# A change to a kernel

A Trainium2 kernel in raw Bass. Each change is traced through the code before it is run; then its result is given, and at the end why.

## The inputs

From the reference program:

~~~python
kernel_name = 'mk_gnn_preln_d2_gnn_r8_9b3e1d'
~~~

The reference program's inputs, by name, type and shape:

~~~text
x: float32 [6250, 64]
src: int32 [206250]
dst: int32 [206250]
edge_attr_64: float32 [206250, 64]
edge_weight: float32 [206250]
node_vec: float32 [6250]
node_vec1: float32 [6250, 1]
node_vec1_n2: float32 [6250, 1]
L0_gnn_gate_w1: float32 [4, 64, 128]
L0_gnn_gate_w2: float32 [4, 1, 64]
L0_gnn_msg_w1: float32 [4, 128, 128]
L0_gnn_msg_w2: float32 [4, 64, 128]
L1_gnn_prob_w: float32 [1, 64]
L1_gnn_review_score_w: float32 [1, 64]
L1_gnn_review_w: float32 [64, 64]
~~~

## The kernel

This version passes the check below. Parts that the changes do not touch are left out, as marked.

~~~python
import concourse.bass as bass
import numpy as np
from concourse import mybir
from contextlib import ExitStack
F32, F32R, I32 = mybir.dt.float32, mybir.dt.float32r, mybir.dt.int32
ALU = mybir.AluOpType
ACT = mybir.ActivationFunctionType
AX = mybir.AxisListType
P = 128
N = 6250
D = 64
E = 206250
H = 4
# ... lines 14 to 16 left out
T = 4
COPIES = 2
B = T * P
NB = 4 * -(-E // (4 * B))
WIN0 = 32
WIN = 128
EP = NB * B
# ... lines 24 to 27 left out
NL = 3
CH = 7
# ... lines 30 to 35 left out
NQ = NB // 4
LAST_M = (NBW - 1) % 4
LIST = EP // P
RUN = 16 * P
RUN_BITS = 11
SORT_BITS = RUN_BITS + 7
# ... lines 42 to 44 left out
SORT_FROM = 10
assert P * RUN >= EP and RUN == 4 * B and NP <= 1 << FIELD
assert COPIES == 2 and NT % CH == 0 and NB >= 12 and NBW > NB - 4 and ROWS * W0 % (P * 5) == 0
def gnn(nc, x, src, dst, src_rows, dst_rows, dst_all, edge_attr, edge_weight, node_vec, node_vec1, node_vec1_n2,
        w1, gate_w2, msg_w2, prob_w, score_w, review_w, out):
    ctx = ExitStack()
    with ctx:
        def sb(name, shape, dt=F32):
            return ctx.enter_context(nc.sbuf_tensor(name, shape, dt))
        def pb(name, shape):
            return ctx.enter_context(nc.psum_tensor(name, shape, F32))
        def sem(name):
            return ctx.enter_context(nc.semaphore(name))
# ... lines 58 to 80 left out
        before = sb("before", [P, P])
# ... lines 82 to 89 left out
        signs = sb("signs", [P, 8])
# ... lines 91 to 113 left out
        earlier = near_offset[:, T * W0:T * W0 + T * P].rearrange("p (t e) -> p t e", t=T)
# ... lines 115 to 124 left out
        runs = [centered[:, :, :].rearrange("p t d -> p (t d)")[:, 0:RUN],
                table_sb[:, :, :].rearrange("p t d -> p (t d)")[:, 0:RUN]]
        key_signs = x_sb[:, :, :].rearrange("p t d -> p (t d)")[:, 0:LIST]
# ... lines 128 to 157 left out
        feat_quads = [parts_flat[0][:, at:at + 4 * T * D].rearrange("p (b t d) -> p b t d", b=4, d=D)
                      for at in (feat_at, feat_at + 4 * T * D, feat_at + 8 * T * D, 0)]
        assert feat_at + 12 * T * D <= 4 * CH * W0 and 4 * T * D <= 4 * WT
# ... lines 161 to 163 left out
        rows_sb = [work[:, k * B:(k + 1) * B] for k in range(8)]
        hot_four = [equal[j][:, :, :].bitcast(F32) for j in range(2)] + [dst_rows_sb[j][:, :, :].bitcast(F32) for j in range(2)]
        window_sums = [sb("window_sum", [WIN, W1])[:, :], parts_flat[0][0:WIN, 4 * WT + WIN:4 * WT + WIN + W1]]
        out_at = ZW + NB * T
        assert 4 * WT + WIN + W1 <= feat_at and 2 * CH * W0 <= out_at and ZW + NB * T + T * W0 + 2 * P <= src_at
        x_windows, out_rows = [[parts_flat[1][:, out_at + (2 * a + j) * D:out_at + (2 * a + j + 1) * D] for j in range(2)]
                               for a in range(2)]
        sum_T = parts_flat[1][0:D, out_at + 4 * D:out_at + 4 * D + WIN]
        ci_windows = [sb(f"ci_windows{j}", [WIN, 1]) for j in range(2)]
        carry_hot = parts_flat[0][:, 4 * WT:4 * WT + WIN]
        carry_at = sb("carry_at", [P, NQ])
        carry_from = beta_scaled[:, 0:NQ - 1]
        first_dst, near_dst = [beta_scaled[0:1, P + a * NB:P + (a + 1) * NB] for a in range(2)]
        inverse = sb("inverse", [P, CH, H])
        empty = sb("empty", [P, CH])
        shift = sb("shift", [P, NT])
# ... lines 180 to 192 stand in the diff
        dots_w_ps = ps_sum[:, 2 * WIN:2 * WIN + 2 * D].rearrange("p (a d) -> p a d", a=2)
        gates_ps = ps_alpha[:, 0:2 * T].rearrange("p (a t) -> p a t", a=2)
        feat_gate_ps = ps_sum[:, 0:T]
        alpha_turned = ps_alpha[:, 2 * P:3 * P].rearrange("p (t r) -> p t r", r=WIN0)[:, :, 0:H]
        loaded = sem("loaded")
        made = sem("made")
        zeroed = sem("zeroed")
        zeroed1 = sem("zeroed1")
# ... lines 201 to 239 left out
        gates_ready = sem("gates_ready")
        terms1_step = sem("terms1_step")
# ... lines 242 to 293 left out
        window_turned = sem("window_turned")
        sum_T_ready = sem("sum_T_ready")
        window_projected = sem("window_projected")
# ... lines 297 to 302 stand in the diff
        carry_ready = sem("carry_ready")
        carry_step = sem("carry_step")
        sums1_landed = sem("sums1_landed")
# ... lines 306 to 309 left out
        sort_step = sem("sort_step")
        sort_turned = sem("sort_turned")
        sort_moved = sem("sort_moved")
# ... lines 313 to 325 left out
        def wait(eng, s, value):
            if not (isinstance(value, int) and value <= 0):
                eng.wait_ge(s, value)
# ... lines 329 to 364 left out
        def last_m(quad):
            return LAST_M if isinstance(quad, int) and quad == NQ - 1 else 3
# ... lines 367 to 378 left out
        def wait_more(eng, s, value):
            if isinstance(value, int) and value <= 0:
                return
            for of, count in FAST_COUNTS:
                if of is s:
                    value = value + count
# ... lines 385 to 395 left out
        def project_bank(t, k):
            return (ps_hidden if t % 2 == 0 else ps_beta)[k]
        def column_bank(t):
            return (ps_T, ps_alpha)[t % 2]
# ... lines 400 to 424 stand in the diff
        assert SETTLE + 9 < NBW
        def fits(eng):
            eng.wait_ge(fits_ready, 1)
            return eng.value_load(fits_sb[0:1, 0:1], min_val=0, max_val=1)
        def window_start(eng, b):
            return eng.value_load(first_node[0:1, bass.ds(b, 1)], min_val=0, max_val=NP - WIN)
        block = ctx.enter_context(nc.Block())
        @block.sync
        def _(sp):
# ... lines 434 to 459 left out
            def load0_windows(b, quad, m):
# ... lines 461 to 464 left out
                first = sp.value_load(first_near[0:1, bass.ds(b, 1)], min_val=0, max_val=N)
                sp.dma_start(window[j][D:P, :].bitcast(F32),
                             window_table[bass.ds(first, WIN0)].rearrange("n a w -> (n a) w")).then_inc(window_in[j], 16)
# ... lines 468 to 475 left out
            for t in range(NT):
                j = t % 2
                for k, n in enumerate((B, HID - B)):
                    sp.wait_ge(high_ready, 2 * t + k + 1)
                    sp.dma_start(rows_of[:, t, k * B:k * B + n], high_row[j][k].bitcast(F32)).then_inc(high_out[j], 16)
# ... lines 481 to 511 left out
            def load_x_window(quad):
                first = window_start(sp, 4 * quad)
                odd = quad % 2
                sp.dma_start(x_windows[odd], x1_table[bass.ds(first, WIN), :]).then_inc(x_window_in[odd], 16)
                sp.dma_start(ci_windows[odd][:, :], node_vec1_n2.rearrange("p (t o) -> (p t) o", o=1)[bass.ds(first, WIN), :]
                             ).then_inc(x_window_in[odd], 16)
            def send_rows(quad):
                first = window_start(sp, 4 * quad)
                sp.wait_ge(out_ready, quad + 1)
# ... lines 521 to 616 left out
        def _(pool):
# ... lines 618 to 673 left out
            def add_rows(quad, m):
                first = pool.value_load(first_near[0:1, bass.ds(4 * quad + m, 1)], min_val=0, max_val=N)
# ... lines 676 to 773 left out
        def _(act):
# ... lines 775 to 947 left out
            def copy_sum1(b, j):
                wait_more(act, summed1_done, b + 1)
                if not (isinstance(b, int) and b < 2):
# ... lines 951 to 954 left out
            def edges1(b, half, j):
# ... lines 956 to 959 left out
                if not (isinstance(b, int) and b == 0):
                    copy_sum1(b - 1, 1 - j)
            def edges1_windows(b, quad, half, m, odd):
                act.wait_ge(dot_step, 4 * b + 4)
                wait(act, terms1_step, 4 * b)
                nc.scalar.activation(gates_ps.rearrange("p a t -> p (a t)"),
                                     dots[:, :, :].rearrange("p a t -> p (a t)"), ACT.Sigmoid).then_inc(gates_ready, 1)
                if m == 2 and quad >= 2:
                    copy_turned(quad - 2)
                if m == last_m(quad) and quad >= 1:
                    copy_window(quad - 1, 1 - odd)
            def copy_constants():
                act.wait_ge(ends_hot_ready, NBW)
                nc.scalar.activation(columns_ps, columns[:, 0:WIN], ACT.Copy).then_inc(constants_ready, 1)
                nc.scalar.activation(dots_w_ps.rearrange("p a d -> p (a d)"), dots_w[:, :, :].rearrange("p a d -> p (a d)"),
                                     ACT.Copy).then_inc(constants_ready, 1)
            def copy_window(quad, odd):
                act.wait_ge(summed1_done, 4 * quad + last_m(quad) + 1)
                wait(act, window_projected, quad - 1)
                nc.scalar.activation(window_sums[odd], ps_beta[odd][0:WIN, 0:W1], ACT.Copy).then_inc(window_copied, 1)
            def copy_turned(quad):
                act.wait_ge(window_turned, quad + 1)
                wait(act, window_projected, quad)
                nc.scalar.activation(sum_T, sum_turned, ACT.Copy).then_inc(sum_T_ready, 1)
            copy_constants()
            every_block(edges1_windows)
            copy_turned(NQ - 2)
            copy_window(NQ - 1, (NQ - 1) % 2)
            copy_turned(NQ - 1)
# ... lines 989 to 1019 left out
        def _(dve):
# ... lines 1021 to 1028 left out
            def norm(sqrts=1):
# ... lines 1030 to 1036 left out
                nc.vector.tensor_scalar(stat[:, 1, :], stat[:, 1, :], 1.0 / D, EPS, ALU.mult, ALU.add).then_inc(sqrt_in, 1)
# ... lines 1038 to 1052 left out
            def find_targets(b, j, keys, here, before_equal, before_target):
# ... lines 1054 to 1058 left out
                nc.vector.tensor_tensor(earlier[:, :, :], equal[j][:, :, :].bitcast(F32),
                                        before[:, :].unsqueeze(1).broadcast_to([P, T, P]), ALU.mult).then_inc(here, 1)
# ... lines 1061 to 1065 left out
                nc.vector.tensor_tensor(target[j][:, :], earlier_max[:, :], keys[j][:, :], ALU.max).then_inc(here, 1)
            def turn_ends(b, j):
                wait_more(dve, transposed, b + 1)
                wait_more(dve, hidden_done, NK * (b - 1))
                nc.vector.tensor_copy(ends_T[j][:, :], ps_T[:, :]).then_inc(ends_ready, 1)
# ... lines 1071 to 1099 left out
            halves = {}
# ... lines 1101 to 1261 left out
            def keep_rows(a, k):
                dve.wait_ge(rows_turned, 4 * a + k + 1)
                n = min(P, NB - k * P)
                kept = (src_all, attn_all)[a].rearrange("p (b t) -> p t b", t=T)[:, :, k * P:k * P + n]
# ... lines 1266 to 1302 left out
            def variance(c, again=0):
                dve.wait_ge(squared, CH * (again * NCH + c + 1))
                nc.vector.tensor_scalar(stat[:, 1, c * CH:(c + 1) * CH], stat[:, 1, c * CH:(c + 1) * CH], 1.0 / D ** 3, EPS,
                                        ALU.mult, ALU.add).then_inc(var_ready, 1)
            def weigh_chunk(c, again=0):
# ... lines 1308 to 1313 left out
                nc.vector.tensor_tensor(q[:, 1, :, 0:H * D].rearrange("p t (h d) -> p t h d", h=H),
                                        q[:, 0, :, 0:H * D].rearrange("p t (h d) -> p t h d", h=H),
                                        inverse[:, :, :].unsqueeze(3).broadcast_to([P, CH, H, D]), ALU.mult).then_inc(part_free, 1)
            def shift_chunk(c, again=0):
                at = slice(c * CH, (c + 1) * CH)
                dve.wait_ge(rooted, again * NCH + c + 1)
                link(nc.vector.reciprocal(stat[:, 3, at], stat[:, 2, at]))
                nc.vector.scalar_tensor_tensor(out=shift[:, at], in0=stat[:, 0, at], scalar=-1.0 / D, in1=stat[:, 3, at],
                                               op0=ALU.mult, op1=ALU.mult).then_inc(shift_ready, 1)
# ... lines 1323 to 1335 left out
            def table_chunk(c, again=0):
                dve.wait_ge(normed, CH * (again * NCH + c + 1))
                nc.vector.tensor_tensor(table_sb[:, c * CH:(c + 1) * CH, 0:D], centered[:, c * CH:(c + 1) * CH, :],
                                        cj_sb[:, c * CH:(c + 1) * CH].unsqueeze(2).broadcast_to([P, CH, D]),
                                        ALU.mult).then_inc(table_ready, 1)
# ... lines 1341 to 1357 left out
            def edges1(b, half, j):
# ... lines 1359 to 1372 left out
                for a in range(2):
                    nc.vector.tensor_tensor(products[:, a, :, :], feat[j][:, :, :],
                                            dots_w[:, a, :].unsqueeze(1).broadcast_to([P, T, D]),
                                            ALU.mult).then_inc(dot_step, 1)
# ... lines 1377 to 1383 left out
                nc.vector.tensor_tensor(feat_gate[:, :], gates[:, 1, :], attn[j][:, :], ALU.mult).then_inc(terms1_step, 1)
                wait_more(dve, gathered1[j], 64 * (half + 1))
                if not (isinstance(b, int) and b < 2):
                    wait_more(dve, summed1_done, b - 1)
                nc.vector.tensor_tensor(terms1[j][:, :, 0:D], ends1[j][:, :, 0:D],
                                        gates[:, 0, :].unsqueeze(2).broadcast_to([P, T, D]), ALU.mult).then_inc(terms1_step, 1)
                wait_more(dve, terms1_step, 4 * b + 2)
                nc.vector.tensor_tensor(feat_gate[:, :].unsqueeze(2), feat_gate[:, :].unsqueeze(2),
                                        ends1[j][:, :, D:D + 1], ALU.mult).then_inc(terms1_step, 1)
# ... lines 1393 to 1419 stand in the diff
                    dve.wait_ge(lists_in, 32)
                    dve.wait_ge(out_set, 16)
                    dve.wait_ge(x1_stored, 16)
# ... lines 1423 to 1428 stand in the diff
                elif part == 1:
                    dve.wait_ge(key_step, 4)
                    nc.vector.scalar_tensor_tensor(out=both, in0=key_signs, scalar=0.0, in1=both, op0=ALU.max,
# ... lines 1432 to 1435 left out
                elif part == 2:
                    dve.wait_ge(key_step, 6)
                    nc.vector.tensor_scalar(both, both, KEY_ONE, None, ALU.bitwise_or).then_inc(key_step, 1)
                    nc.vector.tensor_scalar(key_signs, key_signs, 1.0, -1.0, ALU.min, ALU.max).then_inc(key_step, 1)
# ... lines 1440 to 1455 stand in the diff
                    nc.vector.tensor_copy(runs[1 - SORTED][:, i * B:(i + 1) * B].rearrange("p (c q) -> p c q", q=P),
                                          turn_banks[i % 2][:, :].rearrange("p (c q) -> p c q", q=P)[:, :, ::-1]).then_inc(sort_moved, 1)
            def add_mirrored(first):
                for i in range(first, first + 2):
                    dve.wait_ge(sort_turned, 4 * TURNS + 4 + i + 1)
                    ahead = RUN - (i + 1) * B
                    nc.vector.tensor_tensor(mirror_sums[:, i * B:(i + 1) * B], turn_banks[i % 2][:, :],
                                            runs[SORTED][:, ahead:ahead + B].rearrange("p (c e) -> p c e", e=P)[:, ::-1, ::-1],
                                            ALU.add).then_inc(sort_moved, 1)
            def settle_part(part):
                if part < 2:
                    dve.wait_ge(sort_moved, 4 * TURNS + 8)
                    nc.vector.tensor_reduce(out=reach[:, 5 + part:6 + part], in_=mirror_sums, axis=AX.X,
                                            op=(ALU.max, ALU.min)[part]).then_inc(mirror_step, 1)
                elif part == 2:
                    dve.wait_ge(mirror_step, 2)
                    nc.vector.tensor_scalar(reach[:, 5:7], reach[:, 5:7], 0.0, float(2 * WIN), ALU.not_equal,
                                            ALU.mult).then_inc(mirror_step, 1)
# ... lines 1474 to 1477 left out
                elif part == 6:
                    dve.wait_ge(reach_turned, 1)
                    nc.vector.tensor_reduce(out=reach[0:1, 7:8], in_=turn_banks[0][0:1, 0:P], axis=AX.X,
                                            op=ALU.max).then_inc(mirror_step, 1)
                elif part == 7:
                    dve.wait_ge(mirror_step, 4)
                    nc.vector.tensor_scalar(fits_sb[:, :], reach[0:1, 7:8], float(WIN - 1), None,
                                            ALU.is_le).then_inc(fits_ready, 1)
            def check_part(b):
                if SORT_FROM - 4 <= b < SORT_FROM:
                    key_part(b - SORT_FROM + 4)
                if b in HALVES:
                    sort_half(*HALVES[b])
                if b in MOVES:
                    move_rounds(*MOVES[b])
# ... lines 1493 to 1495 left out
                    add_mirrored(2 * (b - MIRROR - 3))
                if 0 <= b - SETTLE < 8:
                    settle_part(b - SETTLE)
            def edge_gates(b, quad, m):
                if m == 0:
                    dve.wait_ge(feat_in[quad % 4], 16 * (quad // 4 + 1))
                if isinstance(b, int) and b == 0:
                    dve.wait_ge(constants_ready, 2)
                wait(dve, dot_step, 4 * b)
                for a in range(2):
                    nc.vector.tensor_tensor(products[:, a, :, :], feat_quads[quad % 4][:, m, :, :],
                                            dots_w_ps[:, a, :].unsqueeze(1).broadcast_to([P, T, D]),
                                            ALU.mult).then_inc(dot_step, 1)
                wait(dve, gates_ready, b)
                for a in range(2):
                    dve.wait_ge(dot_step, 4 * b + 1 + a)
                    nc.vector.tensor_reduce(out=dots[:, a, :], in_=products[:, a, :, :], axis=AX.X,
                                            op=ALU.add).then_inc(dot_step, 1)
            def finish_rows(quad, half, odd):
                dve.wait_ge(window_projected, quad + 1)
                dve.wait_ge(x_window_in[odd], 32 * (half + 1))
                if not (isinstance(quad, int) and quad < 2):
                    dve.wait_ge(rows_out, 16 * (quad - 1))
                nc.vector.scalar_tensor_tensor(out=out_rows[odd], in0=sum_projected, scalar=ci_windows[odd][:, 0:1],
                                               in1=x_windows[odd], op0=ALU.mult, op1=ALU.add).then_inc(out_ready, 1)
            def match_carry(quad):
                dve.wait_ge(summed1_done, 4 * quad)
                nc.vector.tensor_scalar(carry_hot, columns_ps, carry_at[:, bass.ds(quad, 1)], None,
                                        ALU.is_equal).then_inc(carry_ready, 1)
            def edges1_windows(b, quad, half, m, odd):
                edge_gates(b, quad, m)
                if m == 1 and quad >= 3:
                    finish_rows(quad - 3, (quad - 3) // 2, 1 - odd)
                if m == last_m(quad) and quad >= 1:
                    match_carry(quad)
                if not first_four(b):
                    dve.wait_ge(summed1_done, b - 3)
                nc.vector.tensor_tensor(hot_four[m], columns_ps.unsqueeze(1).broadcast_to([P, T, WIN]),
                                        offset[:, bass.ds(b * T, T)].unsqueeze(2).broadcast_to([P, T, WIN]),
                                        ALU.is_equal).then_inc(hot_ready, 1)
                check_part(b)
                dve.wait_ge(gates_ready, b + 1)
                nc.vector.tensor_tensor(feat_gate_ps, gates_ps[:, 1, :], attn_all[:, b * T:(b + 1) * T], ALU.mult).then_inc(terms1_step, 1)
                dve.wait_ge(gathered1w[m], 64 * (quad + 1))
                nc.vector.tensor_tensor(terms1_windows[m][:, :, 0:D], ends1_windows[m][:, :, 0:D],
                                        gates_ps[:, 0, :].unsqueeze(2).broadcast_to([P, T, D]), ALU.mult).then_inc(terms1_step, 1)
                dve.wait_ge(terms1_step, 4 * b + 2)
                nc.vector.tensor_tensor(feat_gate_ps.unsqueeze(2), feat_gate_ps.unsqueeze(2),
                                        ends1_windows[m][:, :, D:D + 1], ALU.mult).then_inc(terms1_step, 1)
                dve.wait_ge(terms1_step, 4 * b + 3)
                nc.vector.tensor_tensor(terms1_windows[m][:, :, D:W1], feat_quads[quad % 4][:, m, :, :],
                                        feat_gate_ps.unsqueeze(2).broadcast_to([P, T, D]), ALU.mult).then_inc(terms1_step, 1)
            every_block(edges1_windows)
            finish_rows(NQ - 3, (NQ - 3) // 2, (NQ - 3) % 2)
            finish_rows(NQ - 2, (NQ - 2) // 2, (NQ - 2) % 2)
            finish_rows(NQ - 1, (NQ - 1) // 2, (NQ - 1) % 2)
            def add_copies(c):
                q = parts[c % 2]
                wait_more(dve, part_in1[c % 2], 64 * (c // 2 + 1))
                nc.vector.tensor_tensor(q[:, 0, :, 0:W1], q[:, 0, :, 0:W1], q[:, 1, :, 0:W1], ALU.add).then_inc(copies_added, 1)
# ... lines 1556 to 1559 left out
            def finish_chunk(c):
# ... lines 1561 to 1563 left out
                nc.vector.tensor_tensor(mean[:, :, :], q[:, 0, :, 0:D],
                                        ps_sum[:, 0:CH * D].rearrange("p (t d) -> p t d", t=CH), ALU.add).then_inc(mean_step, 1)
                wait_more(dve, mean_step, c + 1)
                nc.vector.tensor_tensor(mean[:, :, :], mean[:, :, :],
                                        ci_sb[:, c * CH:(c + 1) * CH].unsqueeze(2).broadcast_to([P, CH, D]),
                                        ALU.mult).then_inc(part_free, 1)
# ... lines 1570 to 1594 left out
        def _(pe):
            def transpose_ends(b, half, j):
                wait_more(pe, gathered[j], 128 * (half + 1))
                wait_more(pe, ends_ready, b)
                for t in range(T):
                    last = nc.tensor.transpose(ps_T[:, t * P:(t + 1) * P], ends[j][:, t, 0:2 * D], ident[:, :])
                last.then_inc(transposed, 1)
            def first_product(b, k, j):
                if k == 0:
                    wait_more(pe, ends_ready, b + 1)
                wait_more(pe, hidden_ready, NK * b + k + 1 - NL)
                nc.tensor.matmul(ps_hidden[k % NL][:, :], w1_sb[:, k * P:(k + 1) * P], ends_T[j][:, :],
                                 start=True, stop=True).then_inc(hidden_done, 1)
            def turn_far(b, quad, m):
                pe.wait_ge(gathered0[m], 64 * (quad + 1))
                wait(pe, ends_hot_ready, b)
                settle(pe)
                for t in range(T):
                    last = nc.tensor.transpose(ps_T[:, t * P:(t + 1) * P],
                                               ends[m][:, t, 0:2 * D], ident[:, :])
                last.then_inc(transposed, 1)
            def first_product_windows(b, k, half, j):
# ... lines 1617 to 1620 left out
                wait(pe, hidden_ready, NK * b + k + 1 - NL)
# ... lines 1622 to 1625 left out
            def second_product(b, k):
# ... lines 1627 to 1631 left out
                for t in range(T):
                    if k < 2:
                        o, w = ps_alpha[:, t * H + 2 * k:t * H + 2 * k + 2], gate_w2_sb[:, k, 2 * k:2 * k + 2]
                    else:
                        at = (t % 2) * H * D + (k - 2) * D
                        o, w = ps_beta[t // 2][:, at:at + D], msg_w2_sb[:, k - 2, :]
                    last = nc.tensor.matmul(o, hidden[k][:, t * P:(t + 1) * P], w, start=True, stop=True)
                last.then_inc(second_done, 1)
# ... lines 1640 to 1646 left out
            def gate_product(b):
                pe.wait_ge(hidden_ready, NK * b + 2)
                wait(pe, gates_copied, b)
                for c in range(2):
                    for t in range(T):
                        last = nc.tensor.matmul(ps_alpha[t * WIN0:(t + 1) * WIN0, 0:P], gate_w2_sb[:, c, :],
                                                hidden[c][:, t * P:(t + 1) * P], start=(c == 0), stop=(c == 1))
                last.then_inc(gates_done, 1)
            def turn_gates(b):
                pe.wait_ge(gates_copied, b + 1)
                wait(pe, alpha_ready, b)
                nc.tensor.transpose(ps_alpha[:, 2 * P:3 * P], gates_T, ident[:, :]).then_inc(gates_turned, 1)
            def pair_product(b, a):
                pe.wait_ge(hidden_ready, NK * b + 2 * a + 4)
                wait(pe, terms_ready, 2 * (b - 1) + a + 1)
                for i in range(2):
                    last = nc.tensor.matmul(ps_beta[a][i * D:(i + 1) * D, :], msg_w2_sb[:, 2 * a + i, :],
                                            hidden[2 + 2 * a + i][:, :], start=True, stop=True)
                last.then_inc(pair_done, 1)
            def turn_pair(b, a):
                pe.wait_ge(beta_ready, 2 * b + a + 1)
                for t in range(T):
                    last = nc.tensor.transpose(ps_beta[a][:, t * P:(t + 1) * P], beta_T[a][:, t * P:(t + 1) * P],
                                               ident[:, :])
                last.then_inc(beta_turned, 1)
            def sum_quad(b, quad):
                pe.wait_ge(terms_ready, 2 * b + 2)
                pe.wait_ge(src_hot_ready, b + 1)
                wait(pe, quad_copied, quad)
                for t in range(T):
                    for m in range(last_m(quad) + 1):
                        last = nc.tensor.matmul(ps_sum[m * WIN0:(m + 1) * WIN0, 0:W0], hot_quad[m][:, t, :].bitcast(F32),
                                                terms_quad[m][:, t, :], start=(t == 0), stop=(t == T - 1))
                last.then_inc(summed, 1)
            def edges0_windows(b, quad, m):
                half, j = 2 * quad + m // 2, m % 2
                begun = not (isinstance(b, int) and b == 0)
# ... lines 1684 to 1693 left out
                first_product_windows(b, 5, half, j)
                if not is_final(b):
                    first_product_windows(b + 1, 0, half + j, 1 - j)
# ... lines 1697 to 1705 stand in the diff
                first_product(b, 1, j)
                first_product(b, 2, j)
                second_product(b, 0)
# ... lines 1709 to 1728 left out
            def turn_column(t):
                wait(pe, h_T_ready, t - 1)
                for a in range(2):
                    last = nc.tensor.matmul(column_bank(t)[a * D:(a + 1) * D, 0:P], h_parts[a][:, t, :], ident[:, :],
                                            start=True, stop=True)
                last.then_inc(h_turned, 1)
            def project(t):
                pe.wait_ge(h_T_ready, t + 1)
                for k, n in enumerate((B, HID - B)):
                    wait(pe, low_ready, 2 * (t - 2) + k + 1)
# ... lines 1739 to 1750 left out
            def turn_rows(a, k):
# ... lines 1752 to 1758 left out
                wait(pe, src_ready, 4 * a + k - 1)
                for c in range(T):
                    rows = (rows_sb[k][0:n, c * P:(c + 1) * P] if a == 0 else
                            rows_sb[4 + k][0:n, :].rearrange("b (p t) -> b t p", t=T)[:, c, :])
                    last = nc.tensor.transpose(row_banks[k % 2][:, c * P:c * P + n], rows, ident[0:n, 0:n])
                last.then_inc(rows_turned, 1)
# ... lines 1765 to 1796 left out
            def edges1(b, half, j):
# ... lines 1798 to 1803 left out
                for t in range(T):
                    last = nc.tensor.matmul(ps_beta[j][:, t * W1:(t + 1) * W1], equal[j][:, t, :].bitcast(F32), terms1[j][:, t, :],
                                            start=True, stop=True)
                last.then_inc(summed1_done, 1)
            def turn_round(n, i, of):
                wait(pe, sort_moved, 4 * n + i - 1)
                for c in range(4):
                    last = nc.tensor.transpose(turn_banks[i % 2][:, c * P:(c + 1) * P],
                                               runs[of][:, (4 * i + c) * P:(4 * i + c + 1) * P], ident[:, :])
                last.then_inc(sort_turned, 1)
            def turn_rounds(n, first, of, steps):
                pe.wait_ge(sort_step, steps)
                for i in range(first, first + 2):
                    turn_round(n, i, of)
            def mirror_rounds(b):
                if b < 2:
                    turn_rounds(TURNS, 2 * b, SORTED, SORT_STEPS)
                elif b >= 3:
                    pe.wait_ge(sort_moved, 4 * TURNS + 4)
                    for i in range(2 * b - 6, 2 * b - 4):
                        turn_round(TURNS + 1, i, 1 - SORTED)
            def turn_reach():
                pe.wait_ge(reach_ready, 1)
                nc.tensor.transpose(turn_banks[0][0:1, 0:P], reach[:, 0:1], ident[:, :]).then_inc(reach_turned, 1)
            def edges1_windows(b, quad, half, m, odd):
# ... lines 1829 to 1836 left out
                if m == 0:
                    if isinstance(quad, int) and quad < 2:
# ... lines 1839 to 1841 left out
                carries = m == last_m(quad) and not first_four(b)
                for t in range(T):
                    last = nc.tensor.matmul(ps_beta[odd][0:WIN, 0:W1], hot_four[m][:, t, :], terms1_windows[m][:, t, :],
                                            start=(m == 0 and t == 0), stop=(m == last_m(quad) and t == T - 1 and not carries))
                if carries:
                    pe.wait_ge(window_copied, quad)
                    pe.wait_ge(carry_ready, quad)
                    last = nc.tensor.matmul(ps_beta[odd][0:WIN, 0:W1], carry_hot, window_sums[1 - odd], start=False, stop=True)
                last.then_inc(summed1_done, 1)
                if m == 2 and quad >= 2:
                    project_window(quad - 2)
                if m == last_m(quad) and quad >= 1:
                    turn_window(quad - 1)
            def turn_window(quad):
                pe.wait_ge(window_copied, quad + 1)
                wait(pe, sum_T_ready, quad)
                settle(pe)
                nc.tensor.transpose(sum_turned, window_sums[quad % 2][:, D:W1], ident[:, :]).then_inc(window_turned, 1)
            def project_window(quad):
                pe.wait_ge(sum_T_ready, quad + 1)
                wait(pe, out_ready, quad)
                nc.tensor.matmul(sum_projected, sum_T, review_w_sb[:, :], start=True, stop=False)
                nc.tensor.matmul(sum_projected, ident[:, :], window_sums[quad % 2][:, 0:D], start=False,
                                 stop=True).then_inc(window_projected, 1)
            every_block(edges1_windows)
            project_window(NQ - 2)
            turn_window(NQ - 1)
            project_window(NQ - 1)
            def project_sums(c):
                wait_more(pe, copies_added, 2 * c + 2)
                wait_more(pe, feat_T_ready, 2 * c)
                for t in range(CH):
                    last = nc.tensor.transpose(ps_hidden[t // 4][0:D, (t % 4) * P:(t % 4 + 1) * P],
                                               parts[c % 2][:, 0, t, D:W1], ident[:, :])
                last.then_inc(feat_T_done, 1)
                wait_more(pe, feat_T_ready, 2 * c + 2)
                wait_more(pe, mean_step, c)
                for t in range(CH):
                    last = nc.tensor.matmul(ps_sum[:, t * D:(t + 1) * D], feat_T[:, t, :], review_w_sb[:, :],
                                            start=True, stop=True)
                last.then_inc(review_done, 1)
# ... lines 1883 to 1896 left out
def kernel(x, src, dst, edge_attr_64, edge_weight, node_vec, node_vec1, node_vec1_n2, L0_gnn_gate_w1,
# ... lines 1898 to 1904 left out
    first = np.concatenate([np.asarray(L0_gnn_gate_w1).reshape(2 * P, P), np.asarray(L0_gnn_msg_w1).reshape(4 * P, P)])
# ... lines 1906 to 1928 left out
~~~

## The check

Each version is built for the chip and then run in the instruction-level simulator with its race detector on. The run must end, and the outputs must be finite and agree with the reference within bounds. A version can fail by a data race, a semaphore race, a deadlock, NaN or inf, wrong values, a read of memory that it has not written, or a refusal by the build. The simulator fills memory that was never written with NaN and refuses most reads of bytes that still belong to an earlier tile.

## Change 1, to the kernel above

~~~diff
--- before.py
+++ after.py
@@ -180,13 +180,15 @@
         squares = work[:, 0:NT * D].rearrange("p (t d) -> p t d", d=D)
         mean = beta_scaled[:, 0:CH * D].rearrange("p (t d) -> p t d", d=D)
         feat_T = beta[0:D, :, :, :].rearrange("p t h d -> p (t h d)")[:, 0:CH * P].rearrange("d (t p) -> d t p", p=P)
-        ps_T = pb("ps_T", [P, B])
-        ps_hidden = [pb(f"ps_hidden{j}", [P, B]) for j in range(NL)]
+        sort_banks = [pb("ps_hidden", [P, 2 * B]), pb("ps_turn", [P, 2 * B])]
+        ps_hidden = [sort_banks[0][:, 0:B], sort_banks[0][:, B:2 * B], sort_banks[1][:, 0:B]]
+        ps_T = sort_banks[1][:, B:2 * B]
+        assert NL == 3
         ps_beta = [pb(f"ps_beta{j}", [P, B]) for j in range(2)]
         ps_alpha = pb("ps_alpha", [P, B])
         ps_sum = pb("ps_sum", [P, B])
-        sum_turned = ps_hidden[0][0:D, 0:WIN]
-        sum_projected = ps_hidden[1][0:WIN, 0:D]
+        sum_turned = ps_alpha[0:D, P:P + WIN]
+        sum_projected = ps_alpha[0:WIN, 2 * P:2 * P + D]
         turn_banks = [ps_hidden[2], ps_T]
         row_banks = [ps_sum, ps_hidden[2]]
         columns_ps = ps_sum[:, WIN:2 * WIN]
@@ -297,6 +299,7 @@
         out_ready = sem("out_ready")
         rows_out = sem("rows_out")
         x1_stored = sem("x1_stored")
+        sort_zeroed = sem("sort_zeroed")
         out_set = sem("out_set")
         x_window_in = [sem(f"x_window_in{j}") for j in range(2)]
         constants_ready = sem("constants_ready")
@@ -400,25 +403,28 @@
         LAYER0_STEPS = [0]
         LOADS = 13 + H
         def sort_plan():
-            halves, rounds, moves, of, steps, moved, turn, b = {}, {}, {}, 0, 1, 0, 0, SORT_FROM
-            def kept(run):
-                return RUN if run > 256 else -(-LIST // (2 * run)) * 2 * run
-            def two_halves(d, run, turned, length):
+            halves, rounds, moves, of, held, steps, moved, turn, b = {}, {}, {}, 0, 0, 2, 0, 0, SORT_FROM
+            def kept(k, i):
+                return -(-LIST // P) * P if 1 << k < P // (2 if i == 0 else 1) else RUN
+            def two_halves(d, run, turned, length, after):
                 for half in range(2):
-                    halves[b + half] = (of, d, run, turned, length, half, steps, moved)
-                return 1 - of, steps + (2 if run is None else 4), b + 2
+                    halves[b + half] = (of, held, d, run, turned, length, after, half, steps, moved)
+                count = (2 if run is None else 4) * (1 if after is None or after == run else 2)
+                return 1 - of, 1 - held, steps + count, b + 2
             for k in range(1, RUN_BITS + 1):
                 for i in range(k - 1, -1, -1):
-                    of, steps, b = two_halves(1 << i, (1 << k) if k < RUN_BITS else None, False, kept(1 << k))
+                    run = (1 << k) if k < RUN_BITS else None
+                    of, held, steps, b = two_halves(1 << i, run, False, kept(k, i), (1 << i) // 2 if i else run)
             for k in range(RUN_BITS + 1, SORT_BITS + 1):
                 for inward in (True, False):
+                    bits = k - RUN_BITS if inward else RUN_BITS
                     for r in range(2):
                         rounds[b - 1 + r] = (turn, 2 * r, of, steps)
-                        moves[b + r] = (turn, 2 * r, of, None if inward or k == SORT_BITS else k - RUN_BITS)
-                    of, turn, moved, b = 1 - of, turn + 1, 4 * turn + 4, b + 2
-                    for i in range(k - RUN_BITS - 1, -1, -1) if inward else range(RUN_BITS - 1, -1, -1):
+                        moves[b + r] = (turn, 2 * r, of, None if inward or k == SORT_BITS else k - RUN_BITS, 1 << bits - 1)
+                    of, held, turn, moved, b = 1 - of, 0, turn + 1, 4 * turn + 4, b + 2
+                    for i in range(bits - 1, -1, -1):
                         run = (1 << (k - RUN_BITS)) if inward and k < SORT_BITS else None
-                        of, steps, b = two_halves(1 << i, run, inward and i == k - RUN_BITS - 1, RUN)
+                        of, held, steps, b = two_halves(1 << i, run, inward and i == bits - 1, RUN, (1 << i) // 2 if i else None)
             return halves, rounds, moves, of, steps, turn, b
         HALVES, ROUNDS, MOVES, SORTED, SORT_STEPS, TURNS, MIRROR = sort_plan()
         SETTLE = MIRROR + 5
@@ -1393,27 +1399,48 @@
                 wait_more(dve, terms1_step, 4 * b + 3)
                 nc.vector.tensor_tensor(terms1[j][:, :, D:W1], feat[j][:, :, :],
                                         feat_gate[:, :].unsqueeze(2).broadcast_to([P, T, D]), ALU.mult).then_inc(terms1_step, 1)
-            def pairs(a, d):
-                v = runs[a].rearrange("p (b two d) -> p b two d", two=2, d=d)
-                return v[:, :, 0, :], v[:, :, 1, :]
-            def pairs_of_way(a, d, run, way, length):
-                v = runs[a][:, 0:length].rearrange("p (a way b two d) -> p a way b two d", way=2, b=run // (2 * d), two=2, d=d)
-                return v[:, :, way, :, 0, :], v[:, :, way, :, 1, :]
+            def where_bits(keys, bits, gone=None):
+                weights = sorted(bits, reverse=True)
+                names, sizes, at = ["a"], {}, [slice(None), slice(None)]
+                for n, weight in enumerate(weights):
+                    last = n == len(weights) - 1
+                    if weight != gone:
+                        names.append(f"x{n}")
+                        sizes[f"x{n}"] = 2
+                        at.append(bits[weight])
+                    below = weight if last else weight // (2 * weights[n + 1])
+                    if last or below > 1:
+                        names.append(f"g{n}")
+                        sizes[f"g{n}"] = below
+                        at.append(slice(None))
+                listed = " ".join(names)
+                return keys.rearrange(f"p ({listed}) -> p {listed}", **sizes)[tuple(at)]
             def order_pairs(out, of, turned, op):
                 if turned:
                     nc.vector.scalar_tensor_tensor(out=out, in0=of[1], scalar=-1.0, in1=of[0], op0=ALU.mult,
                                                    op1=op).then_inc(sort_step, 1)
                 else:
                     nc.vector.tensor_tensor(out, of[0], of[1], op).then_inc(sort_step, 1)
-            def sort_half(of, d, run, turned, length, half, steps, moved):
+            def sort_half(of, held, d, run, turned, length, after, half, steps, moved):
                 wait(dve, sort_moved, moved)
                 dve.wait_ge(sort_step, steps)
-                if run is None:
-                    order_pairs(pairs(1 - of, d)[half], pairs(of, d), turned, (ALU.min, ALU.max)[half])
-                else:
-                    out, given = pairs_of_way(1 - of, d, run, half, length), pairs_of_way(of, d, run, half, length)
-                    order_pairs(out[half], given, turned, ALU.min)
-                    order_pairs(out[1 - half], given, turned, ALU.max)
+                for op, side in ((ALU.min, half), (ALU.max, 1 - half)):
+                    if run is None and side != 0 and op is ALU.min or run is None and side != 1 and op is ALU.max:
+                        continue
+                    for later in ((None,) if after is None else (half,) if after == run else range(2)):
+                        bits = {d: 0}
+                        if run is not None:
+                            bits[run] = half
+                        if later is not None:
+                            bits[after] = later
+                        given = (where_bits(runs[of][:, 0:length], bits),
+                                 where_bits(sort_banks[held][:, 0:length // 2], bits, d))
+                        bits[d] = side
+                        if later == 1:
+                            out = where_bits(sort_banks[1 - held][:, 0:length // 2], bits, after)
+                        else:
+                            out = where_bits(runs[1 - of][:, 0:length], bits)
+                        order_pairs(out, given, turned, op)
             def key_part(part):
                 ends_of, both = runs[0][:, 0:LIST].bitcast(I32), runs[1][:, 0:LIST].bitcast(I32)
                 if part == 0:
@@ -1423,6 +1450,7 @@
                     nc.vector.tensor_tensor(key_signs, ends_of, both, ALU.subtract).then_inc(key_step, 1)
                     nc.vector.memset(runs[0][:, LIST:RUN], 0.0).then_inc(key_step, 1)
                     nc.vector.memset(runs[1][:, LIST:RUN], 0.0).then_inc(key_step, 1)
+                    nc.vector.memset(sort_banks[0][:, LIST // 2:RUN // 2], 0.0).then_inc(sort_zeroed, 1)
                     dve.wait_ge(key_step, 3)
                     nc.vector.scalar_tensor_tensor(out=ends_of, in0=key_signs, scalar=0.0, in1=both, op0=ALU.min,
                                                    op1=ALU.add).then_inc(key_step, 1)
@@ -1440,16 +1468,30 @@
                 else:
                     dve.wait_ge(key_step, 8)
                     dve.wait_ge(signs_step, 8)
-                    nc.vector.scalar_tensor_tensor(out=runs[0][:, 0:LIST], in0=runs[1][:, 0:LIST], scalar=signs[:, 0:1],
-                                                   in1=key_signs, op0=ALU.mult, op1=ALU.mult).then_inc(sort_step, 1)
-            def move_rounds(n, first, of, turned_by):
+                    dve.wait_ge(sort_zeroed, 1)
+                    for second in range(2):
+                        bits = {1: second}
+                        out = where_bits(sort_banks[0][:, 0:LIST // 2], bits, 1) if second else where_bits(runs[0][:, 0:LIST], bits)
+                        nc.vector.scalar_tensor_tensor(out=out, in0=where_bits(runs[1][:, 0:LIST], bits), scalar=signs[:, 0:1],
+                                                       in1=where_bits(key_signs, bits), op0=ALU.mult,
+                                                       op1=ALU.mult).then_inc(sort_step, 1)
+            def moved_to(i, of, d, second):
+                if d == RUN // 2:
+                    return sort_banks[0][:, (i - 2) * B:(i - 1) * B] if second else runs[1 - of][:, i * B:(i + 1) * B]
+                if second:
+                    return where_bits(sort_banks[0][:, i * B // 2:(i + 1) * B // 2], {d: 1}, d)
+                return where_bits(runs[1 - of][:, i * B:(i + 1) * B], {d: 0})
+            def move_rounds(n, first, of, turned_by, d):
                 for i in range(first, first + 2):
                     dve.wait_ge(sort_turned, 4 * n + i + 1)
-                    if turned_by is None:
-                        nc.vector.tensor_copy(runs[1 - of][:, i * B:(i + 1) * B], turn_banks[i % 2][:, :]).then_inc(sort_moved, 1)
-                    else:
-                        nc.vector.tensor_scalar(runs[1 - of][:, i * B:(i + 1) * B], turn_banks[i % 2][:, :],
-                                                signs[:, turned_by:turned_by + 1], None, ALU.mult).then_inc(sort_moved, 1)
+                    for second in ((i // 2,) if d == RUN // 2 else range(2)):
+                        turned = turn_banks[i % 2][:, :] if d == RUN // 2 else where_bits(turn_banks[i % 2][:, :], {d: second})
+                        if turned_by is None:
+                            moving = nc.vector.tensor_copy(moved_to(i, of, d, second), turned)
+                        else:
+                            moving = nc.vector.tensor_scalar(moved_to(i, of, d, second), turned,
+                                                             signs[:, turned_by:turned_by + 1], None, ALU.mult)
+                    moving.then_inc(sort_moved, 1)
             def mirror_rounds(first):
                 for i in range(first, first + 2):
                     dve.wait_ge(sort_turned, 4 * TURNS + i + 1)
@@ -1697,9 +1739,9 @@
                     first_product_windows(b + 1, 1, half + j, 1 - j)
                 turn_gates(b)
                 pair_product(b, 0)
+                pair_product(b, 1)
                 if m == 0 and begun:
                     sum_quad(b - 1, quad - 1)
-                pair_product(b, 1)
             def edges0(b, half, j):
                 begun = not (isinstance(b, int) and b == 0)
                 first_product(b, 0, j)
~~~

### Trace

1. Hunks in order.
   - PSUM: `ps_T` and the three `ps_hidden` become slices of `sort_banks`, two [128, 1024] tensors. `sum_turned` and `sum_projected` move from `ps_hidden[0]` and `ps_hidden[1]` to `ps_alpha` columns 128:256 and 256:320.
   - New semaphore `sort_zeroed`.
   - `sort_plan`: adds `held`, `after`, a new `kept`, and steps that start at 2.
   - `where_bits` and `sort_half`: one element of each pair sits in `runs[of]`, the other in `sort_banks[held]`.
   - `key_part`: a PSUM memset, and two final writes instead of one.
   - `move_rounds`: writes split between `runs[1 - of]` and `sort_banks[0]`.
   - Layer 0 PE: `pair_product(b, 1)` moves ahead of `sum_quad`.

2. Space. Two tensors of 4 KiB per partition take four banks. `ps_beta` takes two, `ps_alpha` one, `ps_sum` one: eight in all. PE outputs stay in 512-column slices, so each lies in one bank.

3. Operand legality. `order_pairs` gets `given` as one SBUF view and one PSUM view. The Trainium skill allows a VectorE instruction one PSUM tensor input, and there is exactly one. For bits run, d and d/2, `where_bits` leaves p, a, g0 and the last g, which is three free dimensions, as many as the removed `pairs_of_way` had.

4. Sizes. NB = 4 * 101 = 404, LIST = 1616, RUN = 2048, and the padded length is 13 * 128 = 1664. `kept` gives 1664 for k up to 5, and for k = 6 while i > 0; otherwise 2048. 1664 divides by 2 * 64, so every rearrange fits.

5. Does a stage read PSUM padding that was never zeroed? The first full-length stage is k = 6, i = 0. Before it come 1+2+3+4+5+5 = 20 calls, so held = 0 and of = 0. It reads `sort_banks[0]` up to column 1024; columns 832:1024 still hold the zeros of `memset(sort_banks[0][:, LIST // 2:RUN // 2], 0.0)`, because earlier stages write only 0:832. `runs[0][:, LIST:RUN]` was zeroed too. That stage writes all 1024 columns of bank pair 1 for k = 7.

6. Do the step counts match?
   - With a run and `after` = d/2: two halves, two ops, two `later` values, 8 increments; the formula gives 4 * 2.
   - `after == run`: 4 increments, formula 4.
   - `after` None with a run: 4 and 4.
   - `run is None`: on half 0, min has side 0 and max has side 1, so both run. On half 1 both are skipped. That is 4 with `after`, else 2, equal to 2 * 2 and 2.
   
   Key part adds 2, matching the initial `steps` of 2.

7. First trip: k = 1, d = 1, run = 2, after = 2. Half 0 writes to `runs[1]`, half 1 to `sort_banks[1]` with weight 2 removed. The next stage, k = 2, i = 1, has d = 2 and reads `sort_banks[1]` with gone = 2. Layouts agree. At k = 10, i = 0, weight 1024 is removed, and k = 11 begins with d = 1024. At k = 11, i = 0, `after` is None, so everything is in `runs` before the PE turns it.

8. The turn banks lie in `sort_banks[1]`. `turn_rounds` has `pe.wait_ge(sort_step, steps)`, so no sort stage still reads them. Moves write `sort_banks[0]`, and held is reset to 0. For d = 1024, i = 0,1 go to `runs` and i = 2,3 to the two halves of `sort_banks[0]`. For smaller d, chunk i fills i*256 to (i+1)*256.

9. In `move_rounds` only the second of two writes increments `sort_moved`. The first write precedes it on VectorE, whose queue the Trainium skill calls strict FIFO. The skill does not state completion order for it as it does for matmuls, so this is a small doubt. The count, one per i, is what `moved` expects.

10. `pair_product(b, 1)` waits `terms_ready` 2b and `hidden_ready` 6b + 6; `sum_quad(b - 1)` also waits `terms_ready` 2b. Block b's product 5 is issued earlier. Whether that hidden value is made only after a quad copy stands in left-out lines.

11. Now `ps_alpha`. `gates_ps` is `ps_alpha[:, 0:2 * T]`, columns 0:8 on all partitions, written by ScalarE's sigmoid and read by VectorE each block. Columns 128:256 and 256:320 are byte-disjoint from it, but they lie in the same 2 KiB bank. Is every pair of accesses from two engines to that bank ordered?

12. Block 13 (quad 3, m = 1). VectorE runs `edge_gates(13)`, which brings `dot_step` to 56. The sigmoid waits `dot_step` 4 * 13 + 4 = 56 and `terms1_step` 52, already reached, and then writes `gates_ps`. VectorE's next instruction is `finish_rows(0, ...)`, which waits `window_projected` 1, `x_window_in` and, from quad 2 on, `rows_out`, then reads `sum_projected`. None of these waits involves the sigmoid. Its wait on `gates_ready` comes later. So a ScalarE write and a VectorE read of one bank and the same quadrants start off the same event, unordered.

13. PE too. In block 10 (quad 2, m = 2) PE runs `project_window(0)` after `sum_T_ready` 1, with its write in `ps_alpha`. ScalarE has already passed `copy_turned(0)` and goes to sigmoid(11), waiting only `dot_step` 48 and `terms1_step` 44. VectorE has no wait on `window_projected` there. Thus a PE write and a ScalarE write of the bank are unordered. `turn_window(0)` in block 7 is similar against sigmoid(8).

14. Before the change these outputs had `ps_hidden[0]` and `ps_hidden[1]` to themselves, and `gates_ps` shared no bank with them. The Trainium skill says any two of these engines on one bank and quadrant collide, disjoint columns included, and that the hardware does not arbitrate. No line closes this.

15. The sort rewrite holds together by counts, layouts and padding. The unresolved doubt there is step 9, with step 10 resting on unseen lines. The fault met first is the shared `ps_alpha` bank, from block 7 on, with step 12 nearly certain to overlap in time. If conflicts were judged by bytes alone, the columns would be disjoint and the version would survive. The forecast is a PSUM bank conflict.

Verdict before the run: it fails with a data race (chance of passing: 42 in 100).

### Result

The version failed with a data race.

~~~text
PsumBankConflict: PSUM bank conflict (core 0): Activation WRITE(ps_alpha) and the earlier PE WRITE(ps_alpha) both use PSUM bank 6, partitions 0-31, and nothing orders them: the earlier instruction is PE instruction #17179 and engine Activation is only synchronized with PE instructions through #17161.
Prior Instruction I-40804 :  PE Matmult out=[dt.float32@ps_alpha_set+128:[[512, 64], [1, 128]]] in=[dt.float32@ident_set:[[128, 128], [1, 128]], dt.float32@window_sum_set+64:[[128, 128], [1, 64]]] start_tensor_calc=True stop_tensor_calc=True is_transpose=True tile_size=(128, 64) tile_position=(0, 0)  update:S[window_turned]++1
Current Instruction I-25096 : ACT Activation wait:S[terms1_step]>=32 out=[dt.float32@ps_alpha_set:[[512, 128], [1, 8]]] in=[dt.float32@dots_set:[[8, 128], [1, 8]], 0, 1, 0] func=ActivationFunctionType.Sigmoid  update:S[gates_ready]++1
~~~

## Trying a fix

Step 13: the PE transpose at `ps_alpha` column 128 is `turn_window(0)`, and `terms1_step` >= 32 marks sigmoid(8). A repair must move the gates to SBUF, since step 12 lives there too, and order each turn after `finish_rows` has read `sum_projected`, now in the same bank.

~~~diff
--- before.py
+++ after.py
@@ -194,5 +194,5 @@
         columns_ps = ps_sum[:, WIN:2 * WIN]
         dots_w_ps = ps_sum[:, 2 * WIN:2 * WIN + 2 * D].rearrange("p (a d) -> p a d", a=2)
-        gates_ps = ps_alpha[:, 0:2 * T].rearrange("p (a t) -> p a t", a=2)
+        gates_ps = gates[:, :, :]
         feat_gate_ps = ps_sum[:, 0:T]
         alpha_turned = ps_alpha[:, 2 * P:3 * P].rearrange("p (t r) -> p t r", r=WIN0)[:, :, 0:H]
@@ -1891,11 +1891,12 @@
                     last = nc.tensor.matmul(ps_beta[odd][0:WIN, 0:W1], carry_hot, window_sums[1 - odd], start=False, stop=True)
                 last.then_inc(summed1_done, 1)
+                if m == 1 and quad >= 2:
+                    turn_window(quad - 2)
                 if m == 2 and quad >= 2:
                     project_window(quad - 2)
-                if m == last_m(quad) and quad >= 1:
-                    turn_window(quad - 1)
             def turn_window(quad):
                 pe.wait_ge(window_copied, quad + 1)
                 wait(pe, sum_T_ready, quad)
+                wait(pe, out_ready, quad)
                 settle(pe)
                 nc.tensor.transpose(sum_turned, window_sums[quad % 2][:, D:W1], ident[:, :]).then_inc(window_turned, 1)
@@ -1907,4 +1908,5 @@
                                  stop=True).then_inc(window_projected, 1)
             every_block(edges1_windows)
+            turn_window(NQ - 2)
             project_window(NQ - 2)
             turn_window(NQ - 1)
~~~

The window traffic in `ps_alpha` becomes one chain: turn, `copy_turned`, project, `finish_rows`, next turn. Turning at m = 1 follows the VectorE block that holds `finish_rows(quad - 3)`, so the new wait should not close a cycle. The risks are that `gates` is likely an idle SBUF tensor of the same shape, defined in left-out lines, and that the sort rewrite or left-out accesses hide a second fault. Chance of passing: 72 in 100.

The patched version passed the check.

The run confirms that the reported pair is gone and nothing else is reported; it was not a chip run. The patch cures the fault, but no run tested the gate move, the later turns or the wait alone. That `gates` was free, and that PE awaits the block's VectorE terms, are guesses at left-out lines. It gives up gates in PSUM and the earlier turn. The words "must move the gates to SBUF" say too much: waits that order every gate access against the window traffic would also meet the rule (not run). Keeping the turn at the last m, with the wait, is another place (not run); PE would then wait for a VectorE instruction two blocks ahead, and whether that closes a cycle rests on left-out lines.

## Why change 1 failed

The deciding rule is the Trainium skill's: two engines that access one bank and quadrant at the same time collide, whichever columns they use. Here nothing orders PE's `turn_window(0)` against ScalarE's sigmoid of block 8. Before the change `sum_turned` and `sum_projected` lay in `ps_hidden[0]` and `ps_hidden[1]`, apart from the gates and from each other. On a chip, when the two overlap in time, `PSUM_COLLISION` follows and a write is mostly dropped; at disjoint columns this pairing was measured on one host only.

The trace in hindsight. The forecast was right. Step 11 asked the deciding question, and step 13 named the reported pair. The further pairs in steps 12 and 13 were never reported; the patched version removes them by moving `gates_ps` to SBUF. The doubt in step 9 about one `sort_moved` increment for two writes, and the one in step 10 resting on left-out lines, were not reported either; the patched version keeps both places as they were and passed. The trace did not name every conflict. It left out `turn_window` writing `ps_alpha` against `finish_rows` reading it, which the try closed with `wait(pe, out_ready, quad)`. It also left out VectorE's reads of `gates_ps` against PE's window writes and against ScalarE's read in `copy_turned`, which the gate move closed. No run reported any of these.

To carry over. When a PSUM tensor is moved into a bank that another engine reads or writes, list each engine's accesses to the whole bank. For every two accesses by different engines that share a quadrant, find the wait or chain of waits that orders them, even where the columns are disjoint.
